# Multi-layer graph network over a dense 8192-node adjacency matrix

A Trainium2 kernel in raw Bass, and a series of changes to it. Each change is traced through the code, then its result is given.

The kernel makes five sweeps over a 16 by 16 grid of 512 by 512 adjacency blocks, and the tensor, scalar and vector engines walk the list `PLAN` built by `make_plan`. The sync engine streams blocks into SBUF, and the tensor engine multiplies them with `operand` into PSUM accumulators; a "double" block serves two sweeps at once. The vector engine moves sums into `stack` or `partial`, `post` multiplies them by the weights into one of two `natural` banks, and `finish` adds the residual and normalises. The scalar engine computes tanh and square roots, scales each row's own operand for the last sweep, and stores the output rows. Counting semaphores such as `first_taken`, `posted`, `natural_taken` and `out_stored` order the engines.

## The inputs

The reference program's inputs, by name, type and shape:

~~~text
x: float32 [8192, 64]
adj: float32 [8192, 8192]
L0_gnn_W: float32 [2, 128, 64]
L1_gnn_weight: float32 [64, 64]
L1_gnn_bias: float32 [64]
L2_gnn_u: float32 [8192, 64]
L3_gnn_W: float32 [64, 128]
~~~

## The kernel

This version passes the check below. Parts that the changes do not touch are left out, as marked.

~~~python
import concourse.bass as bass
from concourse import mybir
from contextlib import ExitStack
N = 8192
F = 64
P = 128
BLOCK = 512
NB = N // BLOCK
TPB = BLOCK // P
SQUARE = 32
QUARTERS = P // SQUARE
SQUARES = BLOCK // SQUARE
HALF = BLOCK // 2
NT = N // P
SWEEPS = 5
GROUP = 4
NGROUPS = NT // GROUP
X_LOADS = ((0, 0, 4), (1, 4, 8), (3, 8, 16))
RING = 8
HELD = 3
KEPT = (14, 15)
FILL_UP = {2: (6, 7, 8, 9, 10, 11, 12, 13), 4: (7, 8, 9, 10, 11, 12, 13)}
FILLS = {2: (1, 1, 3, 1, 1, 1), 4: (3, 1, 2, 1, 0, 0)}
FILL_DOWN = (1, 3, 4, 5, 6, 2, 7, 8, 9)
RETAINED = tuple((NB - 1, j) for j in range(HELD))
FILL_LAST = tuple((NB - 1, j) for j in (1, 2, 3, 4, NB - 1))
DEGREES_LATER = (0, 1, 2, 3, 4, 5, 6, 7, 8)
DEGREES_AT = 10
DEGREES_BELOW_EARLY = (1, 2)
FILL_HELD = (1, 2)
SHARE = 1.0
TOGETHER = 2
READY_AT = 4
EPS = 1e-5
P_DROP = 0.1
WITH_OWN_OPERAND = (1, 2, 5)
FIRST_CONSTS = 2
LATER_CONSTS = 6
CONSTS_AT = 3
# ... lines 40 to 51 left out
ROWS = [Row(r) for r in range(SWEEPS * NB)]
ROW_OF = {(row.sweep, row.i): row for row in ROWS}
class Block:
    def __init__(self, number, row, j, kind, first, last):
        self.number, self.row, self.j, self.kind, self.first, self.last = number, row, j, kind, first, last
def make_plan():
    plan, count = [], [0]
    def extend(steps):
        for step in steps:
            if callable(step):
                step()
            else:
                plan.append(step)
    def blocks(row, js, kind, at=None):
        for n, j in enumerate(js):
            extend((at or {}).get(n, []))
            whole = {"single": row.single, "double": row.double}.get(kind, js)
            plan.append(("block", Block(count[0], row, j, kind, j == whole[0], j == whole[-1])))
            count[0] += 1
        extend((at or {}).get(len(js), []))
    def late(sweep, i, js, taken=True):
        blocks(ROW_OF[sweep, i], js, "late")
        taking = ("added", plan[-1][1])
        if taken:
            plan.append(taking)
        return taking
    def early(i, js):
        blocks(ROW_OF[1, i], js, "early")
        plan.append(("added_both", plan[-1][1]))
    def row_of(row, post_at, hoisted=False, between=None):
        n_single = 0 if hoisted else len(row.single)
        total = n_single + len(row.double)
        before = [("post", ROWS[row.r - 1])] if row.r % NB or row.sweep == SWEEPS else []
        if row.double:
            post_at = min(post_at, total - 1)
        at = {n: [] for n in range(total + 1)}
        if n_single == 0:
            at[0].append(("first", row))
        if row.own:
            at[min(1, n_single)].append(("turn", row))
        at[min(post_at, total)] += before
        for n in range(1, total + 1):
            at[n] += between(row.i, n) if between else []
        if row.sweep == 4 and row.i == DEGREES_AT:
            at[min(2, total)].append(("degree", row))
        if n_single:
            at[n_single].insert(0, ("first", row))
        if row.double:
            at[total].append(("doubles", row))
            if n_single:
                blocks(row, row.single, "single", {n: at[n] for n in range(n_single)})
            blocks(row, row.double, "double", {n - n_single: at[n] for n in range(n_single, total + 1)})
        else:
            blocks(row, row.single, "single", at)
    def upwards(sweep, between=None):
# ... lines 107 to 109 left out
        def fill_with(n, taken=True):
            takings = []
            for _ in range(n):
                i = fill.pop()
                takings.append(late(sweep, i, [i], taken))
            return takings
# ... lines 116 to 118 left out
        takings = fill_with(fills[0], False)
        plan.extend(takings[:2])
        late(sweep, NB - 1, [NB - 1])
        if bottom.own:
            plan.append(("turn", bottom))
        plan.append(("first", bottom))
        plan.extend(takings[2:])
        takings = fill_with(fills[1], False)
        if bottom.own:
            plan.extend(takings)
        plan.append(("post", bottom))
        if not bottom.own:
            plan.extend(takings)
        fill_with(fills[2])
        for i in range(NB - 2, -1, -1):
            row = ROW_OF[sweep, i]
            if i >= NB - 4:
                plan.append(("first", row))
                turning = [("turn", row)] if row.own else []
                if i == NB - 2:
                    plan.extend(turning)
                if i < NB - 2 and fills[NB - i]:
                    takings = fill_with(fills[NB - i], False)
                    plan.append(("post", ROWS[row.r - 1]))
                    plan.extend(takings)
                    plan.extend(turning)
                    if i == NB - 3:
                        fill_with(fills[NB - i + 1])
                    blocks(row, row.double, "double")
                else:
                    blocks(row, row.double, "double", {1: [("post", ROWS[row.r - 1])] if i < NB - 2 else []})
                plan.append(("doubles", row))
            else:
                row_of(row, 1, between=between)
    def downwards(row):
        if row.i >= 1 and row.i - 1 not in FILL_UP[row.sweep + 1] and row.i - 1 not in KEPT:
            late(row.sweep + 1, row.i - 1, [row.i - 1])
    for row in ROWS[:NB]:
        groups = [(k, [row.i - 1]) for k in range(row.i + 2, NB)] if row.i else []
        at_first = min(1, len(row.single) - 1)
        begin = 3 if row.i == 1 else 2
        starts = [min(begin + c, len(row.single) - 1) for c in range(len(groups))]
        for n, j in enumerate(row.single):
            plan.append(("block", Block(count[0], row, j, "single", n == 0, n == len(row.single) - 1)))
            count[0] += 1
            if n == (at_first if row.r else NB // 2):
                if row.r:
                    plan.append(("post", ROWS[row.r - 1]))
                plan.append(("turn", row))
            for start, (k, js) in zip(starts, groups):
                if start == n:
# ... lines 170 to 175 left out
    upwards(2)
    first, second, third = ROWS[2 * NB: 2 * NB + 3]
    fill = [*FILL_DOWN]
    late(3, fill[0], [fill[0]])
    plan.append(("post", ROWS[2 * NB - 1]))
    takings = [late(3, i, [i], False) for i in fill[1:4]]
    plan.extend(takings[:2])
    blocks(first, first.single, "single")
    plan.append(("first", first))
    plan.extend(takings[2:])
    taking = late(3, fill[4], [fill[4]], False)
    plan.append(("post", first))
    plan.append(taking)
    for i in fill[5:8]:
        late(3, i, [i])
    blocks(second, second.double, "double")
    plan.append(("doubles", second))
    downwards(second)
    plan.append(("post", second))
    blocks(third, third.double[:1], "double")
    late(3, fill[8], [fill[8]])
    blocks(third, third.double[1:], "double")
    plan.append(("doubles", third))
    downwards(third)
    for row in ROWS[2 * NB + 3: 3 * NB]:
        row_of(row, 1 if row.i > 3 else 0)
        downwards(row)
    open_blocks = {i: [*range(i, -1, -1)] for i in range(NB)}
    due = [0.0]
    unturned = [*ROWS[4 * NB:]]
    def of_sweep_5(i, n):
        done = i + 1 if n >= READY_AT else i + 2
        def some():
            due[0] += 1 / SHARE
            ready = {k: [j for j in js if j >= done and (k, j) not in FILL_LAST] for k, js in open_blocks.items()}
            while due[0] >= TOGETHER and any(ready.values()):
                k = max(ready, key=lambda k: (min(len(ready[k]), TOGETHER), max([0, *ready[k]]), k))
                js = ready.pop(k)[:TOGETHER]
                due[0] -= len(js)
                open_blocks[k] = [j for j in open_blocks[k] if j not in js]
                late(SWEEPS, k, js)
        def own():
            if i < DEGREES_AT and n in (3, 5) and unturned and unturned[0].i >= done:
                plan.append(("turn", unturned.pop(0)))
        return [some, own]
    upwards(4, of_sweep_5)
    unposted = [ROWS[4 * NB - 1]]
    for row in ROWS[4 * NB:]:
        row.single = open_blocks[row.i]
        steps = []
        if row.i == NB - 1 or row.i == NB - 2 or row.i % 2:
            steps = [("post", of) for of in unposted]
            unposted = []
        unposted.append(row)
        if len(row.single) == 1:
            blocks(row, row.single, "single")
            plan.append(("first", row))
            plan.extend(steps)
        else:
            blocks(row, row.single, "single", {1: steps})
            plan.append(("first", row))
        if row.i == 13:
            plan.extend(("scale", of) for of in unturned)
        if row.i == 9:
            plan.extend(("turn", of) for of in unturned)
        if row.i == 5:
            plan.extend(("turn_rest", of) for of in unturned)
    for row in unposted:
        plan.append(("post", row))
    return plan
PLAN = make_plan()
BLOCKS = [block for what, block in PLAN if what == "block"]
ADDED = [last for what, last in PLAN if what in ("added", "added_both")]
DEGREE_BLOCKS = [
    b for b in BLOCKS
    if b.row.sweep == 1 and b.kind == "single" and (b.row.i not in DEGREES_LATER or b.j == b.row.i)
    or b.row.sweep == 1 and b.kind == "double" and b.row.i in DEGREES_BELOW_EARLY
    or b.row.sweep == 2 and b.kind == "double" and b.row.i in DEGREES_LATER
    or b.row.sweep == 3 and b.kind == "double" and b.row.i not in DEGREES_BELOW_EARLY]
DEGREE_GROUPS = len({b.row.r for b in DEGREE_BLOCKS})
PARTS = 3
def degree_part(row):
    return row.sweep - 1
class Load:
    def __init__(self, place, slot, turn, first):
        self.place, self.slot, self.turn, self.uses = place, slot, turn, [first]
def make_loads():
    loads, of, kept, held, retained, turns = [], [], {}, {}, {}, {}
# ... lines 264 to 295 left out
LOADS, LOAD_OF = make_loads()
def used(row, kind):
    return next(b.number for b in BLOCKS if b.row is row and b.kind == kind and b.last) + 1
def rows_with_doubles(r):
    return sum(bool(row.double) for row in ROWS[: r + 1])
def rows_with_first(r):
    return sum(bool(row.single or not row.double) for row in ROWS[: r + 1])
def turned_by_tensor(row):
    return row.sweep == 2 and row.i == NB - 1
def closed_by_tensor(row):
    return row.sweep != 4 or row.i > NB - 4
def posts(r):
    return sum(closed_by_tensor(row) for row in ROWS[: r + 1])
def rows_turned_back(r):
    return sum(not closed_by_tensor(row) for row in ROWS[: r + 1])
def rows_with_own(r):
    return sum(turned_by_tensor(row) for row in ROWS[: r + 1])
def rows_in_squares(r):
    return sum(row.own and not turned_by_tensor(row) for row in ROWS[: r + 1])
def added_to(row):
    return max([n + 1 for n, last in enumerate(ADDED) if last.row is row], default=0)
SPARE = [("spare", 0), ("spare", 1)]
SINGLE = [("single_acc", 0), ("single_acc", 1)]
IDLE_FOR = 24
# ... lines 320 to 350 left out
PLACE_OF, USED_BEFORE = make_places()
# ... lines 352 to 367 left out
FRESH, HELD_OVER = make_begun()
def gnn_kernel(nc, adj, x, w_both, w_own, bias, u, identity, ones, out):
    f32 = mybir.dt.float32
    ALU = mybir.AluOpType
    ACT = mybir.ActivationFunctionType
    ctx = ExitStack()
    with ctx:
        def sb(name, shape):
            return ctx.enter_context(nc.sbuf_tensor(name, shape, f32))
        def bank(name):
            return ctx.enter_context(nc.psum_tensor(name, [P, BLOCK], f32))
        def sem(name):
            return ctx.enter_context(nc.semaphore(name))
# ... lines 381 to 407 left out
        eps = sb("eps", [P, 1])
        double_acc = [bank(f"double_acc{i}") for i in range(2)]
        single_acc = [bank(f"single_acc{i}") for i in range(2)]
        natural = [bank(f"natural{i}") for i in range(2)]
        spare = [bank(f"spare{i}") for i in range(2)]
        banks = {"spare": spare, "single_acc": single_acc}
        def bank_of(key):
            name, n = PLACE_OF[key]
            return banks[name][n]
        places = {"ring": ring, "held": held, "kept": kept}
        loaded = {"ring": [sem(f"ring_loaded{i}") for i in range(RING)],
                  "held": [sem(f"held_loaded{i}") for i in range(HELD)],
                  "kept": [sem(f"kept_loaded{i}") for i in range(len(KEPT))]}
        x_loaded = [sem(f"x_loaded{i}") for i in range(len(X_LOADS))]
        first_consts = sem("first_consts")
        later_consts = sem("later_consts")
        u_loaded = [sem(f"u_loaded{i}") for i in range(2)]
        out_stored = [sem(f"out_stored{i}") for i in range(2)]
        eps_set = sem("eps_set")
        blocks_used = sem("blocks_used")
        turned = sem("turned")
        posted = sem("posted")
        half_taken = sem("half_taken")
        half_posted = sem("half_posted")
        half_done = sem("half_done")
        turned_back = sem("turned_back")
        deg_summed = sem("deg_summed")
        deg_turned = sem("deg_turned")
        fold_made = sem("fold_made")
        deg_squared = sem("deg_squared")
        deg_cleared = sem("deg_cleared")
        step = sem("step")
        deg_added = sem("deg_added")
        deg_folded = sem("deg_folded")
        first_taken = sem("first_taken")
        partial_added = sem("partial_added")
        added_taken = sem("added_taken")
        sums_ready = sem("sums_ready")
        natural_taken = sem("natural_taken")
        deg_taken = sem("deg_taken")
        var_ready = sem("var_ready")
# ... lines 449 to 457 left out
        def data_of(b):
            load = LOAD_OF[b.number]
            return places[load.place][:, load.slot, :]
        def wait_loaded(wait_ge, b):
            load = LOAD_OF[b.number]
            wait_ge(loaded[load.place][load.slot], 16 * (load.turn + 1))
        def wait_saved(wait_ge, r):
            first = rows_with_doubles(min(r, NB - 1))
            if r < NB and first:
                wait_ge(partial_added, first)
            if r >= NB and rows_with_doubles(r) > first:
                wait_ge(partial_saved, rows_with_doubles(r) - first)
        def wait_partial(wait_ge, row):
            if row.sweep == 1:
                return
            before = ROW_OF[row.sweep - 1, row.i]
            if before.double:
                wait_saved(wait_ge, before.r)
        def wait_operand(wait_ge, sweep, j):
            if sweep == 1:
                wait_ge(first_ready, j * TPB // GROUP + 1)
            elif sweep == 2:
                wait_ge(tanh_ready, ROW_OF[1, j].r + 1)
            else:
                wait_ge(norm_ready, ROW_OF[sweep - 1, j].r + 1 - NB)
        def tiles(i):
            return slice(i * TPB, (i + 1) * TPB)
        def half_of(half):
            return slice(half * F, (half + 1) * F)
        def nodes_of(half):
            return slice(half * HALF, (half + 1) * HALF)
        block = ctx.enter_context(nc.Block())
        @block.sync
        def _(sp):
            last_in = {}
            for n, load in enumerate(LOADS):
                b = load.uses[0]
                for piece, (at, first, end) in enumerate(X_LOADS):
                    if at == n:
                        cut = slice(first * GROUP, end * GROUP)
                        sp.dma_start(resid[:, cut, :], x[:, cut, :]).then_inc(x_loaded[piece], 16)
                old = last_in.get((load.place, load.slot))
                if old:
                    sp.wait_ge(blocks_used, old.uses[-1].number + 1)
                    if old.uses[0] in DEGREE_BLOCKS:
                        sp.wait_ge(deg_added, DEGREE_BLOCKS.index(old.uses[0]) + 1)
                last_in[load.place, load.slot] = load
                sp.dma_start(places[load.place][:, load.slot, :], adj[b.row.i, b.j])\
                    .then_inc(loaded[load.place][load.slot], 16)
        @block.gpsimd
        def _(pool):
            pool.memset(w_stack[:, 2:4, :], 0.0).then_inc(weights_cleared, 1)
            pool.memset(deg_quarter[:, 1:], 0.0).then_inc(deg_cleared, 1)
            for row in ROWS:
                if row.sweep == 3:
                    pool.wait_ge(norm_ready, row.r - 1 - NB)
                    pool.dma_start(u_in[:, row.r % 2], u[:, tiles(row.i), :]).then_inc(u_loaded[row.r % 2], 16)
        @block.tensor
        def _(pe):
            waited = {}
            def wait_new(semaphore, value):
                if waited.get(semaphore.name, 0) < value:
                    waited[semaphore.name] = value
                    pe.wait_ge(semaphore, value)
            def tiles_of(b):
                return data_of(b).rearrange("p (t i) -> p t i", t=TPB)
            def one_product(b, acc):
                stream = tiles_of(b)
                for t in range(TPB):
                    for h in range(2):
                        last = nc.tensor.matmul(
                            acc[half_of(h), 0:HALF], operand[:, b.j * TPB + t, half_of(b.row.half)],
                            stream[:, t, nodes_of(h)], start=b.first and t == 0, stop=b.last and t == TPB - 1)
                return last
            def single(b):
                if b.first:
                    wait_place(("single", b.row.r))
                return one_product(b, single_acc[b.row.r % 2])
            def wait_place(key):
                for what, of in USED_BEFORE[key]:
                    if what == "added":
                        wait_new(added_taken, ADDED.index(of) + 1)
                    elif what == "turn":
                        wait_new(own_ready, rows_with_own(of.r))
                    elif what == "single":
                        wait_new(first_taken, rows_with_first(of.r))
                    else:
                        wait_new(deg_taken, 1)
            def two_products(b, acc):
                stream = tiles_of(b)
                for t in range(TPB):
                    for half in range(2):
                        last = nc.tensor.matmul(
                            acc[half_of(half), :], operand[:, b.j * TPB + t, half_of(half)], stream[:, t, :],
                            start=b.first and t == 0, stop=b.last and t == TPB - 1)
                return last
            def double(b):
                if b.first and rows_with_doubles(b.row.r - 2):
                    wait_new(sums_ready, rows_with_doubles(b.row.r - 2))
                    wait_saved(wait_new, b.row.r - 2)
                return two_products(b, double_acc[b.row.r % 2])
            group_bank = [None]
            def early_or_late(b):
                if b.first:
                    wait_place(b.number)
                    group_bank[0] = bank_of(b.number)
                return (two_products if b.kind == "early" else one_product)(b, group_bank[0])
            def turn(row):
                wait_new(later_consts, 16 * LATER_CONSTS)
                wait_operand(wait_new, row.sweep, row.i)
                wait_place(("turn", row.r))
                acc = bank_of(("turn", row.r))
                for k in range(2):
                    for h in range(2):
                        t = 2 * h + k
                        last = nc.tensor.matmul(acc[half_of(h), k * P:(k + 1) * P], operand[:, row.i * TPB + t, half_of(row.half)], ident[:, :], start=True, stop=True)
                last.then_inc(turned, 1)
            def post(row):
                if row.double:
                    wait_new(sums_ready, rows_with_doubles(row.r))
                else:
                    if row is ROWS[-1]:
                        wait_new(half_taken, 1)
                    else:
                        wait_new(first_taken, rows_with_first(row.r))
                if row.sweep == 1:
                    wait_new(first_consts, 16 * FIRST_CONSTS)
                else:
                    wait_new(later_consts, 16 * LATER_CONSTS)
                if turned_by_tensor(row):
                    wait_new(own_ready, rows_with_own(row.r))
                elif row.own:
                    wait_new(squares_ready, rows_in_squares(row.r))
                if row.r >= 2:
                    before = ROWS[row.r - 2]
                    if before.sweep <= 2:
                        wait_new(tanh_ready, before.r + 1)
                    else:
                        wait_new(natural_taken, before.r + 1 - 2 * NB)
                acc = natural[row.r % 2]
                stacked = partial[:, row.i, :] if row.sweep == SWEEPS else stack[:, row.r % 2, :]
                for t in range(TPB):
                    if row is ROWS[-1] and t == TPB // 2:
                        last.then_inc(half_posted, 1)
                        wait_new(first_taken, rows_with_first(row.r))
                        acc = double_acc[0]
                    for c in range(2):
                        nodes = slice(t * P + c * F, t * P + (c + 1) * F)
                        last = nc.tensor.matmul(acc[half_of(c), t * F:(t + 1) * F], stacked[:, nodes],
                                                w_stack[:, row.sweep - 1, :], start=True, stop=True)
                last.then_inc(posted, 1)
            def degrees(row):
                wait_new(fold_made, 1)
                wait_new(deg_cleared, 1)
                wait_new(deg_squared, DEGREE_GROUPS)
                wait_place(("degree", row.r))
                acc = bank_of(("degree", row.r))
                for part in range(PARTS):
                    last = nc.tensor.matmul(acc[:, 0:NB * SQUARES], fold_sb[:, :],
                                            deg_quarter[:, part].rearrange("p i b -> p (i b)"), start=part == 0, stop=part == PARTS - 1)
                last.then_inc(deg_summed, 1)
# ... lines 619 to 633 left out
        def _(act):
            deviations = [0]
            def deviation(n, slot):
                deviations[0] += 1
                act.wait_ge(var_ready, deviations[0])
                nc.scalar.activation(sd[:, slot, 0:n], moments[:, slot, 0:n, 1], ACT.Sqrt, bias=eps[:, 0:1]).then_inc(sd_ready, 1)
            def scale_own(row):
                wait_operand(act.wait_ge, row.sweep, row.i)
                act.wait_ge(deg_taken, 1)
                if row.r >= (SWEEPS - 1) * NB + 2:
                    act.wait_ge(squares_ready, rows_in_squares(row.r - 2))
                for t in range(TPB):
                    last = nc.scalar.activation(scaled[:, row.r % 2, t], operand[:, row.i * TPB + t, half_of(row.half)],
                                                ACT.Copy, scale=deg_plus[:, row.i, t:t + 1])
                last.then_inc(own_scaled, 1)
            act.wait_ge(eps_set, 1)
            for g in range(2):
                deviation(GROUP, g % 2)
            act.wait_ge(weights_cleared, 1)
            upper, lower = half_of(0), half_of(1)
            act.dma_start(w_stack[upper, 0, :], w_both[upper, 0, :]).then_inc(first_consts, 16)
            act.dma_start(w_stack[lower, 0, :], w_own[upper, 0, :]).then_inc(first_consts, 16)
            def load_constants():
                act.dma_start(w_stack[upper, 2:SWEEPS:2, :], w_both[upper, 2:SWEEPS:2, :]).then_inc(later_consts, 16)
                act.dma_start(w_stack[upper, 1, :], w_own[lower, 0, :]).then_inc(later_consts, 16)
                act.dma_start(w_stack[lower, 1:4:2, :], w_both[lower, 1:4:2, :]).then_inc(later_consts, 16)
                act.dma_start(w_stack[lower, 4, :], w_own[lower, 1, :]).then_inc(later_consts, 16)
                for to, of in ((bias_sb, bias), (ident, identity)):
                    act.dma_start(to[:], of[:]).then_inc(later_consts, 16)
            for g in range(2, NGROUPS):
                deviation(GROUP, g % 2)
            for what, row in PLAN:
                if what in ("block", "added", "added_both"):
                    continue
                slot = row.r % 2
                if what == "doubles" and row.sweep > 1:
                    act.wait_ge(blocks_used, used(row, "double"))
                    other = half_of(1 - row.half)
                    nc.scalar.copy(partial[other, row.i, :], double_acc[slot][other, :]).then_inc(partial_saved, 1)
                elif what == "scale" or what == "turn" and row.sweep == SWEEPS and row is not ROWS[-1]:
                    scale_own(row)
                elif what == "turn" and turned_by_tensor(row):
                    act.wait_ge(turned, rows_with_own(row.r))
                    got = bank_of(("turn", row.r))
                    for h in range(2):
                        last = nc.scalar.copy(stack[half_of(1 - row.half), slot, nodes_of(h)], got[half_of(h), 0:HALF])
                    last.then_inc(own_ready, 1)
                elif what == "post":
                    if row.r == CONSTS_AT:
                        load_constants()
                    if row.sweep <= 2:
                        act.wait_ge(posted, posts(row.r))
                        got = natural[slot][:, 0:TPB * F].rearrange("p (t f) -> p t f", t=TPB)
                        to = operand[:, tiles(row.i), F:2 * F] if row.sweep == 1 else tanh_out[:, slot]
                        nc.scalar.activation(to, got, ACT.Tanh).then_inc(tanh_ready, 1)
                    if row.sweep in (2, 3, 4):
                        deviation(TPB, 0)
                    if row.sweep == SWEEPS:
                        if row is ROWS[-1]:
                            act.wait_ge(half_done, 1)
                            first = slice(row.i * TPB, row.i * TPB + TPB // 2)
                            act.dma_start(out[:, first, :], resid[:, first, :]).then_inc(out_stored[slot], 16)
                            act.wait_ge(natural_taken, row.r + 1 - 2 * NB)
                            rest = slice(row.i * TPB + TPB // 2, (row.i + 1) * TPB)
                            act.dma_start(out[:, rest, :], resid[:, rest, :]).then_inc(out_stored[slot], 16)
                            continue
                        act.wait_ge(natural_taken, row.r + 1 - 2 * NB)
                        act.dma_start(out[:, tiles(row.i), :], resid[:, tiles(row.i), :]).then_inc(out_stored[slot], 16)
            for slot in range(2):
                act.wait_ge(out_stored[slot], 16 * (NB // 2 + slot))
        @block.vector
        def _(dve):
            steps = [0]
            def link(instruction):
                steps[0] += 1
                instruction.then_inc(step, 1)
                dve.wait_ge(step, steps[0])
            norms = [0]
            def variances(values, n, slot):
                for t in range(n):
                    last = nc.vector.bn_stats(stats[:, slot, t, :], values[:, t, :])
                link(last)
                for t in range(n):
                    last = nc.vector.bn_aggr(moments[:, slot, t, :], stats[:, slot, t, :])
                last.then_inc(var_ready, 1)
            def normalize(values, n, slot):
                norms[0] += 1
                dve.wait_ge(sd_ready, norms[0])
                link(nc.vector.reciprocal(rsd[:, 0:n], sd[:, slot, 0:n]))
                for t in range(n):
                    last = nc.vector.tensor_scalar(centred[:, t, :], values[:, t, :], moments[:, slot, t, 0:1],
                                                   rsd[:, t:t + 1], ALU.subtract, ALU.mult)
                link(last)
            def first_variances(g):
                dve.wait_ge(x_loaded[next(n for n, (_, _, end) in enumerate(X_LOADS) if g < end)], 16)
                variances(resid[:, g * GROUP:(g + 1) * GROUP, :], GROUP, g % 2)
            def first_operand(g):
                if g + 1 < NGROUPS:
                    first_variances(g + 1)
                cut = slice(g * GROUP, (g + 1) * GROUP)
                normalize(resid[:, cut, :], GROUP, g % 2)
                nc.vector.tensor_scalar_max(operand[:, cut, 0:F], centred[:, :, :], 0.0).then_inc(first_ready, 1)
            def make_folding():
                dve.wait_ge(later_consts, 16 * LATER_CONSTS)
                link(nc.vector.reduce_sum(lane[:, :], ident[:, :].rearrange("p (q r) -> p r q", q=QUARTERS),
                                          axis=mybir.AxisListType.X))
                nc.vector.tensor_copy(fold_sb[:, :].rearrange("p (q r) -> p q r", q=QUARTERS),
                                      lane[:, :].unsqueeze(1).to_broadcast([P, QUARTERS, SQUARE])).then_inc(fold_made, 1)
            folds = [0]
            def add_degrees(n, b):
# ... lines 744 to 751 left out
                else:
                    link(nc.vector.tensor_tensor(acc, acc, data[:, 0:2 * BLOCK], ALU.add))
                    nc.vector.tensor_tensor(acc, acc, data[:, 2 * BLOCK:], ALU.add).then_inc(deg_added, 1)
                dve.wait_ge(deg_added, n + 1)
                if n + 1 == len(DEGREE_BLOCKS) or DEGREE_BLOCKS[n + 1].row is not b.row:
# ... lines 757 to 759 left out
                    dve.wait_ge(deg_folded, folds[0])
                    nc.vector.transpose(acc[:, BLOCK:], acc[:, 0:BLOCK]).then_inc(deg_turned, 1)
                    dve.wait_ge(deg_turned, folds[0])
                    if folds[0] == 1:
                        dve.wait_ge(deg_cleared, 1)
                    nc.vector.reduce_sum(deg_quarter[:, degree_part(b.row), b.row.i, :],
                                         acc[:, BLOCK:].rearrange("p (b c) -> p b c", c=SQUARE),
                                         axis=mybir.AxisListType.X).then_inc(deg_squared, 1)
            def add_to(to, got, fresh):
                if fresh:
                    return nc.vector.tensor_copy(to, got)
                return nc.vector.tensor_tensor(to, got, to, ALU.add)
            def turn_in_squares(row, features=range(F // SQUARE)):
                if row.sweep == SWEEPS:
                    dve.wait_ge(own_scaled, row.r + 1 - (SWEEPS - 1) * NB)
                    before = ROW_OF[SWEEPS - 1, row.i]
                    dve.wait_ge(*((sums_ready, rows_with_doubles(before.r)) if before.double else (first_taken, rows_with_first(before.r))))
                    own, stacked = scaled[:, row.r % 2], partial[:, row.i, :]
                else:
# ... lines 779 to 790 left out
            def wait_stack(row):
                if closed_by_tensor(ROWS[row.r - 2]):
                    dve.wait_ge(posted, posts(row.r - 2))
                else:
                    dve.wait_ge(turned_back, rows_turned_back(row.r - 2))
            def turn_back(row):
                dve.wait_ge(sums_ready, rows_with_doubles(row.r))
                for c in range(F // SQUARE):
                    at = row.half * F + c * SQUARE
                    sums = stack[at:at + SQUARE, row.r % 2, :].rearrange("p (t n) -> p t n", t=TPB)
                    for q in range(QUARTERS):
                        part = slice(q * SQUARE, (q + 1) * SQUARE)
                        last = nc.vector.transpose(by_node[part, :, c * SQUARE:(c + 1) * SQUARE], sums[:, :, part])
                last.then_inc(turned_back, 1)
                dve.wait_ge(turned_back, rows_turned_back(row.r))
            def take_first(row):
                if row.double and not row.single:
                    return
                if 2 <= row.r < (SWEEPS - 1) * NB:
                    wait_stack(row)
                part = half_of(row.half)
                stacked = partial[part, row.i, :] if row.sweep == SWEEPS else stack[part, row.r % 2, :]
                if row.single:
                    dve.wait_ge(blocks_used, used(row, "single"))
                wait_partial(dve.wait_ge, row)
                if added_to(row):
                    dve.wait_ge(added_taken, added_to(row))
                if not row.single:
                    last = nc.vector.tensor_copy(stacked, partial[part, row.i, :])
                else:
                    got = single_acc[row.r % 2]
                    for h in range(2):
                        to = stacked[:, nodes_of(h)]
                        if row is ROWS[-1] and h == 1:
                            last.then_inc(half_taken, 1)
                        if HELD_OVER[row.r]:
                            last = nc.vector.tensor_tensor(to, got[half_of(h), 0:HALF], partial[part, row.i, nodes_of(h)], ALU.add)
                        else:
                            last = nc.vector.tensor_copy(to, got[half_of(h), 0:HALF])
                last.then_inc(first_taken, 1)
            def take_doubles(row):
                part, other = half_of(row.half), half_of(1 - row.half)
                got = double_acc[row.r % 2]
                if row.single:
                    dve.wait_ge(blocks_used, used(row, "double"))
                    dve.wait_ge(first_taken, rows_with_first(row.r))
                    before = stack[part, row.r % 2, :]
                else:
# ... lines 839 to 843 left out
                    before = partial[part, row.i, :]
                last = nc.vector.tensor_tensor(stack[part, row.r % 2, :], got[part, :], before, ALU.add)
                last.then_inc(sums_ready, 1)
                if row.sweep == 1:
                    add_to(partial[other, row.i, :], got[other, :], ("doubles", row.r, row.sweep + 1) in FRESH)\
                        .then_inc(partial_added, 1)
            def take_added(last, count):
# ... lines 851 to 860 left out
            def take_both(last, count):
                dve.wait_ge(blocks_used, last.number + 1)
                if count:
                    dve.wait_ge(added_taken, count)
                got = bank_of(("taken", last.number))
                add_to(partial[:, last.row.i, :], got[:, :], ("added", count, 1) in FRESH).then_inc(added_taken, 1)
            def take_degrees(row):
                dve.wait_ge(deg_summed, 1)
# ... lines 869 to 876 left out
            def finish(row):
# ... lines 878 to 883 left out
                if row.sweep == 3:
# ... lines 885 to 889 left out
                    link(nc.vector.tensor_tensor(value, value, with_bias, ALU.add))
                if not closed_by_tensor(row):
                    turn_back(row)
                    got = by_node[:, :, :]
                if row.sweep in (3, 4):
                    if closed_by_tensor(row):
                        dve.wait_ge(posted, posts(row.r))
                    nc.vector.tensor_tensor(value, got, value, ALU.add).then_inc(natural_taken, 1)
                    dve.wait_ge(natural_taken, row.r + 1 - 2 * NB)
                if row.sweep in (2, 4):
                    variances(value, TPB, 0)
                    normalize(value, TPB, 0)
                    nc.vector.tensor_scalar_max(operand[:, tiles(row.i), 0:F], centred[:, 0:TPB, :], 0.0)\
                        .then_inc(norm_ready, 1)
                if row.sweep == 3:
                    variances(value, TPB, 0)
                    normalize(value, TPB, 0)
                    nc.vector.scalar_tensor_tensor(operand[:, tiles(row.i), F:2 * F], centred[:, 0:TPB, :], 0.0,
                                                   keep[:, :, :], ALU.max, ALU.mult).then_inc(norm_ready, 1)
                if row.sweep == SWEEPS:
                    if row is ROWS[-1]:
                        dve.wait_ge(half_posted, 1)
                    else:
                        dve.wait_ge(posted, posts(row.r))
                    for t in range(TPB):
                        if row is ROWS[-1] and t == TPB // 2:
                            last.then_inc(half_done, 1)
                            dve.wait_ge(posted, posts(row.r))
                            got = double_acc[0][:, 0:TPB * F].rearrange("p (t f) -> p t f", t=TPB)
                        at = row.i * TPB + t
                        last = nc.vector.scalar_tensor_tensor(value[:, t, :], got[:, t, :], rdeg[:, at:at + 1],
                                                              value[:, t, :], ALU.mult, ALU.add)
                    last.then_inc(natural_taken, 1)
            nc.vector.memset(eps[:, :], EPS).then_inc(eps_set, 1)
            first_variances(0)
            for g in range(NGROUPS):
                first_operand(g)
            count = 0
            for what, of in PLAN:
                if what == "block":
                    if of in DEGREE_BLOCKS:
                        add_degrees(DEGREE_BLOCKS.index(of), of)
                elif what == "turn" and not turned_by_tensor(of):
                    turn_in_squares(of, range(F // SQUARE - 1) if of is ROWS[-1] else range(F // SQUARE))
                elif what == "turn_rest":
                    turn_in_squares(of, range(F // SQUARE - 1, F // SQUARE))
                elif what == "first":
                    take_first(of)
                    if of.r == 2 * NB:
                        make_folding()
                elif what == "doubles":
                    take_doubles(of)
                elif what == "added":
# ... lines 943 to 951 left out
def kernel(x, adj, L0_gnn_W, L1_gnn_weight, L1_gnn_bias, L2_gnn_u, L3_gnn_W):
# ... lines 953 to 955 left out
    def by_partition(a):
        return np.ascontiguousarray(np.asarray(a).reshape(NT, P, F).transpose(1, 0, 2))
# ... lines 958 to 974 left out
    aps = {name: nc.dram_tensor("in_" + name, a.shape, mybir.dt.float32, kind="ExternalInput").ap()
           for name, a in arrays.items()}
    aps["out"] = nc.dram_tensor("out_rows", (P, NT, F), mybir.dt.float32, kind="ExternalOutput").ap()
# ... lines 978 to 982 left out
~~~

## The check

Each version is built for the chip and then run in the instruction-level simulator with its race detector on. The run must end, and the outputs must be finite and agree with the reference within bounds. A version can fail by a data race (a PSUM bank conflict among them), a semaphore race, a deadlock, NaN or inf, wrong values, a read of memory that it has not written, or a refusal by the build. The simulator fills memory that was never written with NaN and refuses most reads of bytes that still belong to an earlier tile.

## Change 1, to the kernel above

~~~diff
--- before.py
+++ after.py
@@ -689,18 +689,10 @@
                     if row.sweep in (2, 3, 4):
                         deviation(TPB, 0)
                     if row.sweep == SWEEPS:
-                        if row is ROWS[-1]:
-                            act.wait_ge(half_done, 1)
-                            first = slice(row.i * TPB, row.i * TPB + TPB // 2)
-                            act.dma_start(out[:, first, :], resid[:, first, :]).then_inc(out_stored[slot], 16)
-                            act.wait_ge(natural_taken, row.r + 1 - 2 * NB)
-                            rest = slice(row.i * TPB + TPB // 2, (row.i + 1) * TPB)
-                            act.dma_start(out[:, rest, :], resid[:, rest, :]).then_inc(out_stored[slot], 16)
-                            continue
                         act.wait_ge(natural_taken, row.r + 1 - 2 * NB)
                         act.dma_start(out[:, tiles(row.i), :], resid[:, tiles(row.i), :]).then_inc(out_stored[slot], 16)
-            for slot in range(2):
-                act.wait_ge(out_stored[slot], 16 * (NB // 2 + slot))
+            for s in out_stored:
+                act.wait_ge(s, 16 * NB // 2)
         @block.vector
         def _(dve):
             steps = [0]
~~~

The scalar engine now stores the last row's output with one DMA after `natural_taken`, in place of two half-row DMAs, and both closing waits on `out_stored` become `16 * NB // 2`. Two things are to be checked: whether the `natural_taken` value waited for covers all `TPB` tiles of the last row in `resid`, and whether each `out_stored` semaphore receives exactly `NB // 2` increments of 16.

`ROWS[-1]` has `row.r` 79, so the scalar engine waits for `natural_taken` at 79 + 1 - 32 = 48. `finish` adds one for each row of sweeps 3, 4 and 5, 16 rows a sweep, so 48 is the total and includes the last row's own increment. That increment sits on the `scalar_tensor_tensor` of `t` = 3. The Trainium skill's page "PSUM — Partial Sum Buffer" states that the vector engine's queue is strictly first in, first out, so the instructions of tiles 0, 1 and 2 run ahead of it; in the kernel that passes, the fifteen earlier rows of sweep 5 are already stored whole after the same increment. All of `tiles(row.i)` in `resid` is final when the DMA is issued. `half_done` is still raised and has no waiter.

Sweep 5 has `row.r` from 64 to 79, eight even and eight odd. `make_plan` puts each of these rows into `unposted` once and posts it once, and each post now issues one store with `.then_inc(out_stored[slot], 16)`. Each semaphore ends at 8 * 16 = 128, and `16 * NB // 2` is 128. Both closing waits are met exactly when the eight stores of their slot have landed.

Verdict: it passes the check.

Result: the version passed the check.

## Change 2, on top of change 1

This one passes the check and is taken as given; a later change starts from it.

~~~diff
--- before.py
+++ after.py
@@ -198,7 +198,7 @@
     plan.append(("doubles", third))
     downwards(third)
     for row in ROWS[2 * NB + 3: 3 * NB]:
-        row_of(row, 1 if row.i > 3 else 0)
+        row_of(row, 1)
         downwards(row)
     open_blocks = {i: [*range(i, -1, -1)] for i in range(NB)}
     due = [0.0]
@@ -427,9 +427,6 @@
         blocks_used = sem("blocks_used")
         turned = sem("turned")
         posted = sem("posted")
-        half_taken = sem("half_taken")
-        half_posted = sem("half_posted")
-        half_done = sem("half_done")
         turned_back = sem("turned_back")
         deg_summed = sem("deg_summed")
         deg_turned = sem("deg_turned")
@@ -576,10 +573,7 @@
                 if row.double:
                     wait_new(sums_ready, rows_with_doubles(row.r))
                 else:
-                    if row is ROWS[-1]:
-                        wait_new(half_taken, 1)
-                    else:
-                        wait_new(first_taken, rows_with_first(row.r))
+                    wait_new(first_taken, rows_with_first(row.r))
                 if row.sweep == 1:
                     wait_new(first_consts, 16 * FIRST_CONSTS)
                 else:
@@ -597,10 +591,6 @@
                 acc = natural[row.r % 2]
                 stacked = partial[:, row.i, :] if row.sweep == SWEEPS else stack[:, row.r % 2, :]
                 for t in range(TPB):
-                    if row is ROWS[-1] and t == TPB // 2:
-                        last.then_inc(half_posted, 1)
-                        wait_new(first_taken, rows_with_first(row.r))
-                        acc = double_acc[0]
                     for c in range(2):
                         nodes = slice(t * P + c * F, t * P + (c + 1) * F)
                         last = nc.tensor.matmul(acc[half_of(c), t * F:(t + 1) * F], stacked[:, nodes],
@@ -670,7 +660,7 @@
                     act.wait_ge(blocks_used, used(row, "double"))
                     other = half_of(1 - row.half)
                     nc.scalar.copy(partial[other, row.i, :], double_acc[slot][other, :]).then_inc(partial_saved, 1)
-                elif what == "scale" or what == "turn" and row.sweep == SWEEPS and row is not ROWS[-1]:
+                elif what == "turn" and row.sweep == SWEEPS:
                     scale_own(row)
                 elif what == "turn" and turned_by_tensor(row):
                     act.wait_ge(turned, rows_with_own(row.r))
@@ -813,8 +803,6 @@
                     got = single_acc[row.r % 2]
                     for h in range(2):
                         to = stacked[:, nodes_of(h)]
-                        if row is ROWS[-1] and h == 1:
-                            last.then_inc(half_taken, 1)
                         if HELD_OVER[row.r]:
                             last = nc.vector.tensor_tensor(to, got[half_of(h), 0:HALF], partial[part, row.i, nodes_of(h)], ALU.add)
                         else:
@@ -899,15 +887,8 @@
                     nc.vector.scalar_tensor_tensor(operand[:, tiles(row.i), F:2 * F], centred[:, 0:TPB, :], 0.0,
                                                    keep[:, :, :], ALU.max, ALU.mult).then_inc(norm_ready, 1)
                 if row.sweep == SWEEPS:
-                    if row is ROWS[-1]:
-                        dve.wait_ge(half_posted, 1)
-                    else:
-                        dve.wait_ge(posted, posts(row.r))
+                    dve.wait_ge(posted, posts(row.r))
                     for t in range(TPB):
-                        if row is ROWS[-1] and t == TPB // 2:
-                            last.then_inc(half_done, 1)
-                            dve.wait_ge(posted, posts(row.r))
-                            got = double_acc[0][:, 0:TPB * F].rearrange("p (t f) -> p t f", t=TPB)
                         at = row.i * TPB + t
                         last = nc.vector.scalar_tensor_tensor(value[:, t, :], got[:, t, :], rdeg[:, at:at + 1],
                                                               value[:, t, :], ALU.mult, ALU.add)
~~~

## Change 3, on top of change 2

~~~diff
--- before.py
+++ after.py
@@ -198,7 +198,7 @@
     plan.append(("doubles", third))
     downwards(third)
     for row in ROWS[2 * NB + 3: 3 * NB]:
-        row_of(row, 1)
+        row_of(row, 1 if row.i > 3 else 0)
         downwards(row)
     open_blocks = {i: [*range(i, -1, -1)] for i in range(NB)}
     due = [0.0]
@@ -234,8 +234,6 @@
         else:
             blocks(row, row.single, "single", {1: steps})
             plan.append(("first", row))
-        if row.i == 13:
-            plan.extend(("scale", of) for of in unturned)
         if row.i == 9:
             plan.extend(("turn", of) for of in unturned)
         if row.i == 5:
~~~

The "scale" steps leave the plan, and in sweep 3 the row with `row.i` equal to 3 again has the previous row's post before its first block. Two things are to be checked: whether the "turn" step alone makes `scale_own` raise `own_scaled` once for each sweep-5 row, and whether everything the earlier `post` waits for is produced by steps ahead of it.

In the version it starts from, the scalar engine's branch is `elif what == "turn" and row.sweep == SWEEPS:`, and `scale_own` is defined only in that engine's block, so a "scale" step does not call it. Each sweep-5 row stands in `unturned` once. `own` moves it into a "turn" with `unturned.pop(0)`, or `row.i == 9` gives the rest one "turn" each. That makes 16 calls in order of `row.r` 64 to 79, each raising `own_scaled` by one. `turn_in_squares` waits for `row.r + 1 - (SWEEPS - 1) * NB`, 1 to 16, and "turn_rest" waits for 16 again. Every count is reached.

The moved post is that of `third`, `ROWS[34]`. It waits for `sums_ready`, raised at `("doubles", third)`, for `later_consts`, issued in sweep 1 at `CONSTS_AT`, and for `natural_taken` at 32 + 1 - 32 = 1, raised by `finish` of `first`. The pool's `u` load for it waits for `norm_ready` 34 - 1 - 16 = 17, sixteen from sweep 2 and one from `first`. All these steps precede the `row_of` call, so the post needs none of the blocks it now precedes.

Verdict: it passes the check.

Result: the version passed the check.

## Change 4, to the kernel above

~~~diff
--- before.py
+++ after.py
@@ -915,7 +915,6 @@
                         if row is ROWS[-1] and t == TPB // 2:
                             last.then_inc(half_done, 1)
                             dve.wait_ge(posted, posts(row.r))
-                            got = double_acc[0][:, 0:TPB * F].rearrange("p (t f) -> p t f", t=TPB)
                         at = row.i * TPB + t
                         last = nc.vector.scalar_tensor_tensor(value[:, t, :], got[:, t, :], rdeg[:, at:at + 1],
                                                               value[:, t, :], ALU.mult, ALU.add)
~~~

In `finish`, the last row no longer switches `got` to `double_acc[0]` at `t == TPB // 2`, while `post` is unchanged. Two things are to be checked: whether the bank `got` names for the second-half tiles is the one into which `post` writes those products, and whether the wait on `posted` orders those matmuls before the reads.

In `post`, the branch at `t == TPB // 2` still sets `acc = double_acc[0]`, so tiles 2 and 3 of row 79 are written into columns 128 to 255 of that bank. `natural[1]` receives only tiles 0 and 1, columns 0 to 127. In `finish`, `got` now keeps for `t` = 2 and 3 the bank it named for `t` = 0 and 1, `natural[1]`. Columns 128 to 255 there were last written by the post of `ROWS[77]`, the preceding odd row, which put all four of its tiles in that bank; `ROWS[78]` uses `natural[0]`. The two banks do not match.

`posted` rises on the matmul that ends the row, and matmuls complete in program order, so `dve.wait_ge(posted, posts(row.r))` does order the `double_acc[0]` writes before the `t` = 2 read. No bank is shared while both engines run, and the bytes read are written and finite.

That order protects products nobody reads. Products of row 77 are scaled by the last row's `rdeg` and added to `value`, so 256 nodes of the output get wrong values.

Verdict: it gives wrong values.

Result: the version gave wrong values.

~~~text
output 0 (8192, 64): relative error 5.415e-02 (under 2e-2 is asked for); farthest at (361, 4): 67.18097686767578 for 21.02703094482422
~~~
